# A change to a kernel

A Trainium2 kernel in raw Bass. Each change is traced through the code before it is run; then its result is given, and at the end why.

## The inputs

From the reference program:

~~~python
kernel_name = 'mk_macaron_d2_jaxref_r8_4f1001'
~~~

The reference program's inputs, by name, type and shape:

~~~text
L0_attn_hidden_states: float32 [4, 1024, 256]
L0_attn_Wq: float32 [2048, 256]
L0_attn_bq: float32 [2048]
L0_attn_Wk: float32 [512, 256]
L0_attn_bk: float32 [512]
L0_attn_Wv: float32 [512, 256]
L0_attn_bv: float32 [512]
L0_attn_Wo: float32 [256, 2048]
L0_ffn_weight: float32 [256, 256]
L0_ffn_bias: float32 [256]
L1_attn_w_qkv: float32 [256, 6144]
L1_attn_w_out: float32 [2048, 256]
L1_ffn_Wr: float32 [256, 1]
L1_ffn_br: float32 [1]
L1_ffn_W1: float32 [256, 1024]
L1_ffn_b1: float32 [1024]
L1_ffn_W2: float32 [1024, 256]
L1_ffn_b2: float32 [256]
~~~

## The kernel

This version passes the check below. Parts that the changes do not touch are left out, as marked.

~~~python
import concourse.bass as bass
from concourse import mybir
from contextlib import ExitStack
F32 = mybir.dt.float32
F32R = mybir.dt.float32r
BF16 = mybir.dt.bfloat16
ALU = mybir.AluOpType
ACT = mybir.ActivationFunctionType
AX = mybir.AxisListType
P = 128
B, S, D = 4, 1024, 256
KT = D // P
TB = S // P
NT = B * TB
H, HD = 16, 128
KVH = 4
GQ = H // KVH
CH = 512
# ... lines 19 to 23 left out
MAGIC = 1.5 * 2.0 ** 23
# ... lines 25 to 33 left out
class Shared:
    def __init__(self, nc, ctx):
        def sb(name, shape, dt):
            return ctx.enter_context(nc.sbuf_tensor(name, shape, dt))
# ... lines 38 to 52 left out
    def sem(self, name):
        self.sems.append(self.nc.alloc_semaphore(name=name))
        return self.sems[-1]
# ... lines 56 to 59 left out
def setup_phase(nc, sh, x_in, w_in, bias_in):
    with ExitStack() as ctx:
        def sb(name, shape, dt):
            return ctx.enter_context(nc.sbuf_tensor(name, shape, dt))
# ... lines 64 to 68 left out
        wq = sb("qw_int", [P, KT, D], BF16)
# ... lines 70 to 82 left out
        def _(pool):
            nc.gpsimd.memset(sh.ident[:], 0.0).then_inc(s_id, 1)
            pool.wait_ge(s_id, 1)
            nc.gpsimd.affine_select(out=sh.ident[:], in_=sh.ident[:], compare_op=ALU.not_equal, fill=1.0,
                                    base=0, pattern=[[-1, P]], channel_multiplier=1).then_inc(s_id, 1)
# ... lines 88 to 122 left out
def aggregate(nc, dve, sh, s_mv, g, n=TB, lo=0):
# ... lines 124 to 139 left out
def quant_ffn_phase(nc, sh, tag, batches):
    G = TB
    with ExitStack() as ctx:
        def sb(name, shape, dt):
            return ctx.enter_context(nc.sbuf_tensor(f"{tag}_{name}", shape, dt))
# ... lines 145 to 195 left out
        def _(pool):
# ... lines 197 to 205 left out
            def add(g):
# ... lines 207 to 221 left out
        def _(act):
            def convert(g, first):
# ... lines 224 to 227 left out
                for j in range(G + 1):
                    if j < G:
                        nc.scalar.activation(qm[:, j, :], xn[:, j, :], ACT.Copy, scale=rec[:, j:j + 1],
                                             bias=MAGIC).then_inc(s_qm, 1)
# ... lines 232 to 268 left out
def ln_rstd(nc, pool, sh, ln, g, n=TB, lo=0):
# ... lines 270 to 275 left out
PAIR = 2 * D
# ... lines 277 to 289 left out
class Plan:
    def __init__(self, begin, end, rows, chain, tail):
        self.rows = rows
        self.at, self.first, self.last = {}, {}, {}
        t = begin
        for kind, b, earliest in chain:
# ... lines 296 to 303 left out
        for kind, b in tail:
# ... lines 305 to 324 left out
    def job(self, t):
        if t not in self.at:
            return None
        kind, b, s = self.at[t]
        if s not in STEPS[kind][0]:
            return None
        name, part = STEPS[kind][0][s]
        return name, self.no[kind, b], part
# ... lines 333 to 335 left out
        if kind in HIGHS:
# ... lines 337 to 339 left out
        self.taker.append((kind in ACT_TAKES, counts[key]))
    def made(self, kind, v, part):
        return self.place[kind, v, part] + 1
class Chain:
    def __init__(self, nc, sh, sb):
        def region(name, width):
            base = nc.sbuf_base
            plain = sb(name, [P, width], F32)
# ... lines 348 to 362 left out
        self.before = sb("before", [P, P], F32)
# ... lines 364 to 375 left out
        self.zero, self.one = self.cols[:, 0:1], self.cols[:, 1:2]
        self.tiles = r1[:].rearrange("p (t d) -> p t d", t=TB)
        self.xs = r1[:, 0:2 * PAIR].rearrange("p (a d) -> p a d", a=2)
# ... lines 379 to 389 left out
    def begin(self, sh, tag, plan, ps_job, tile):
        def sem(name):
            return sh.sem(f"{tag}_{name}")
        self.plan, self.ps_job, self.tile = plan, ps_job, tile
        self.ln = Ln(sh, tag)
        self.made, self.high, self.taken, self.took = (sem(n) for n in ("made", "high", "taken", "took"))
        self.xs_set, self.w_hi, self.w_lo = sem("xs"), sem("w_hi"), sem("w_lo")
        self.q_xn, self.q_amax, self.q_sc, self.q_rec, self.q_qm, self.q_qb, self.q_bias, self.q_add = (
            sem(f"q_{n}") for n in ("xn", "amax", "scale", "rec", "qm", "qb", "bias", "add"))
        self.f_xn, self.f_dot, self.f_l, self.f_half, self.f_add, self.f_nm, self.f_e, self.f_cmp = (
            sem(f"f_{n}") for n in ("xn", "dot", "l", "half", "add", "nm", "e", "cmp"))
        self.f_part, self.f_rank, self.f_hot, self.f_sel, self.f_es, self.f_zs, self.f_zi, self.f_wt = (
            sem(f"f_{n}") for n in ("part", "rank", "hot", "sel", "es", "zs", "zi", "wt"))
        self.f_g, self.f_gh, self.f_gl, self.f_oh = (sem(f"f_{n}") for n in ("g", "gh", "gl", "oh"))
        self.f_ol = sem("f_ol")
# ... lines 405 to 427 left out
        kind, b, s = c.plan.at[t]
        for part, steps in ((W1, W1_STEPS), (W2, W2_STEPS)):
# ... lines 430 to 438 left out
def split_mlp(nc, pool, c, part, v, src):
    hi, lo = weight_unit(c, part, v)
    f, m = v // 8, v % 8 // 2
    if part == W1:
        pool.wait_ge(c.made, c.plan.made("G", f, 0) if m < 2 else c.plan.made("M1", f, m - 2))
    else:
        pool.wait_ge(c.made, c.plan.made("HX", f, 1) if m == 0 else c.plan.made("M2", f, m - 1))
    n = mlp_split(part, v)
    nc.gpsimd.tensor_tensor(hi, src, c.zero.to_broadcast([P, D]), ALU.add).then_inc(c.w_hi, 1)
    pool.wait_ge(c.w_hi, n)
    nc.gpsimd.tensor_tensor(lo, src, hi.bitcast(F32), ALU.subtract).then_inc(c.w_lo, 1)
    pool.wait_ge(c.w_lo, n)
def pool_constants(nc, pool, c, s_const):
# ... lines 452 to 454 left out
    nc.gpsimd.iota(c.r2[:, 0:P].bitcast(mybir.dt.int32), pattern=[[1, P]], base=0, channel_multiplier=0).then_inc(s_const, 1)
# ... lines 456 to 461 left out
def pool_background(nc, pool, sh, c, t):
    if t not in c.plan.at:
        return
    kind, b, s = c.plan.at[t]
# ... lines 466 to 468 left out
    if kind in QUANT:
        if s == 6:
            pool.wait_ge(c.q_xn, TB * (n + 1))
            at = c.group(b, 0, TB)
            nc.gpsimd.tensor_tensor(at, at, sh.bias_half[:].unsqueeze(1).to_broadcast([P, TB, D]), ALU.add).then_inc(c.q_bias, 1)
        if 14 <= s < 18:
# ... lines 475 to 478 left out
            nc.gpsimd.tensor_tensor(at, at, c.half, ALU.add).then_inc(c.q_add, 1)
    if kind in ROUTED and s in HALVES:
# ... lines 481 to 483 left out
        nc.gpsimd.tensor_tensor(at, c.half, at, ALU.add).then_inc(c.f_add, 1)
def act_evict(nc, act, c, t):
    if not c.plan.job(t - 1):
        return
    kind, v, part = c.plan.job(t - 1)
    if kind in ("QP", "M2", "SC"):
        return
    act.wait_ge(c.made, c.plan.made(kind, v, part))
# ... lines 492 to 498 left out
    elif kind == "R":
        nc.scalar.activation(c.row[:, part * CH:(part + 1) * CH], src[:], ACT.Copy).then_inc(c.took, 1)
# ... lines 501 to 508 left out
    else:
        if part:
            act.wait_ge(c.f_gl, 2 * v + 1)
        for j in range(4):
            last = nc.scalar.activation(c.g[:, j, :], src[:, j * P:(j + 1) * P], ACT.Gelu,
                                        bias=c.b1[:, 4 * part + j:4 * part + j + 1])
# ... lines 515 to 518 left out
def act_background(nc, act, c, t):
    if t not in c.plan.at:
        return
    kind, b, s = c.plan.at[t]
    n = c.plan.no[kind, b]
    if kind in QUANT:
        if s in (8, 10):
            if s == 8:
                act.wait_ge(c.q_rec, n + 1)
            for j in range(s // 2 * 4 - 16, s // 2 * 4 - 12):
                nc.scalar.activation(c.tiles[:, j, :], c.tiles[:, j, :], ACT.Copy, scale=c.rec[:, j:j + 1],
                                     bias=MAGIC).then_inc(c.q_qm, 1)
        if s in (9, 11):
            lo = 4 * (s == 11)
            act.wait_ge(c.q_qm, TB * n + lo + 4)
            nc.scalar.activation(c.qb[:, lo:lo + 4, :], c.tiles[:, lo:lo + 4, :], ACT.Copy, bias=-MAGIC).then_inc(c.q_qb, 1)
    if kind in ROUTED:
# ... lines 536 to 541 left out
        if s == 14:
            act.wait_ge(c.f_nm, n + 1)
            nc.scalar.activation(c.ex[:], c.logit[:], ACT.Exp, bias=c.peak[:, 0:1]).then_inc(c.f_e, 1)
# ... lines 545 to 547 left out
def dve_evict(nc, dve, sh, c, t):
    if not c.plan.job(t - 1):
        return
    kind, v, part = c.plan.job(t - 1)
    b = c.plan.at[t - 1][1]
    if kind in ACT_TAKES:
        return
    src = c.bank(kind, v, part)
    if kind in ("X", "G"):
        dve.wait_ge(c.high, c.plan.high[kind, v, part])
    else:
        dve.wait_ge(c.made, c.plan.made(kind, v, part))
# ... lines 560 to 566 left out
    elif kind == "X":
        at_ = (slice(None), v % 2, slice(None), slice(PAIR // 2 * part, PAIR // 2 * (part + 1)))
        nc.vector.tensor_tensor(c.xl[at_], src[:].rearrange("p (k t) -> p k t", k=KT), c.xh[at_].bitcast(F32),
                                ALU.subtract).then_inc(c.taken, 1)
    elif kind == "G":
        nc.vector.tensor_reduce(c.zsum[:, 0:1], src[:, D:D + TB], AX.X, ALU.add).then_inc(c.f_zs, 1)
        nc.vector.tensor_tensor(c.fl, src[:, 0:D].rearrange("p (k t) -> p k t", k=KT), c.fh.bitcast(F32),
                                ALU.subtract).then_inc(c.taken, 1)
# ... lines 575 to 578 left out
    elif kind == "M2":
        if part:
            dve.wait_ge(c.taken, c.plan.by_dve["M2", v, part - 1])
        nc.vector.tensor_tensor(c.o[:], src[:, 0:D], c.o[:] if part else c.b2[:], ALU.add).then_inc(c.taken, 1)
# ... lines 583 to 618 left out
def dve_background(nc, dve, sh, c, t):
    if t not in c.plan.at:
        return
    kind, b, s = c.plan.at[t]
# ... lines 623 to 627 left out
    if kind == "X" and 4 <= s < 8:
        part = s - 4
        if part >= 2:
            dve.wait_ge(c.made, c.plan.made("X", n, part - 2))
        for j in range(2):
            layernorm_tile(nc, sh, c.xs[:, part % 2, j * D:(j + 1) * D], c.x(b, 2 * part + j), 2 * part + j).then_inc(c.xs_set, 1)
    if kind in QUANT:
# ... lines 635 to 647 left out
    if kind in ROUTED:
# ... lines 649 to 656 left out
        if s == 9:
            dve.wait_ge(c.f_dot, TB * n + TB)
            nc.vector.tensor_scalar(c.logit[:], c.logit[:], c.br[:, 0:1], None, ALU.add).then_inc(c.f_l, 1)
# ... lines 660 to 665 left out
        if s == 26:
            dve.wait_ge(c.f_cmp, 23 * n + 23)
            nc.vector.tensor_tensor(c.part_rank[:], c.higher[:, 0], c.higher[:, 1], ALU.add).then_inc(c.f_part, 1)
            dve.wait_ge(c.f_part, n + 1)
            nc.vector.tensor_tensor(c.rank[:], c.part_rank[:], c.higher[:, 2], ALU.add).then_inc(c.f_rank, 1)
# ... lines 671 to 679 left out
        if s in (38, 40):
            i = (s - 38) // 2
            dve.wait_ge(c.f_gh, 2 * n + i + 1)
            nc.vector.tensor_tensor(c.gl[:, 4 * i:4 * i + 4, :], c.g, c.gh[:, 4 * i:4 * i + 4, :].bitcast(F32),
                                    ALU.subtract).then_inc(c.f_gl, 1)
        if s == 49:
            dve.wait_ge(c.f_oh, n + 1)
            nc.vector.tensor_tensor(c.ofl, c.o[:], c.ofh.bitcast(F32), ALU.subtract).then_inc(c.f_ol, 1)
def pe_background(nc, pe, sh, c, t):
    if not c.plan.job(t):
        return
    kind, v, part = c.plan.job(t)
# ... lines 692 to 751 left out
    last.then_inc(c.made, 1)
# ... lines 753 to 756 left out
PK = 2 * HD
KROW = 2 * PK + 2
N_STEPS = {6: 0, 8: 1, 10: 2, 12: 3}
def linear_rows():
    rows = {}
# ... lines 762 to 772 left out
        for s, part in N_STEPS.items():
            rows.setdefault(LOOP * (b - 1) + s, []).append(("N", b, part))
    return rows
def linear_attention_phase(nc, sh, c, a):
    rows = linear_rows()
# ... lines 778 to 780 left out
    made, high, by_dve = plan.made, plan.high, plan.by_dve
    kv_time = {}
    for t in range(BEGIN, END):
        for kind, v, part in rows.get(t, []):
            if kind == "KV":
                kv_time[t] = len(kv_time), v, part
    made_time = {}
    for t in range(BEGIN, END + LAG):
        for kind, v, part in rows.get(t, []):
            if kind == "MADE":
                made_time[t] = 2 * v + part
    with ExitStack() as ctx:
        def sb(name, shape, dt):
            return ctx.enter_context(nc.sbuf_tensor(f"li_{name}", shape, dt))
        def pair(name, shape):
            return sb(f"{name}_hi", shape, F32R), sb(f"{name}_lo", shape, F32R)
        def sem(name):
            return sh.sem(f"li_{name}")
        KV = KVH * HD
        xh, xl, w_raw = c.xh, c.xl, c.tiles.rearrange("p t d -> p (t d)")
        xs = sb("xn", [P, PAIR], F32)
        wh, wl = pair("wkv", [P, KT, 2 * KV])
        bkv = sb("bkv", [P, 2 * KV], F32)
        z = sb("z", [P, 3, 2 * PK], F32)
        ekk = sb("ekk", [P, 2, PK], F32)
        f = sb("f", [P, 2, CH], F32)
        ph, pl = pair("phi", [P, LAG + 1, CH])
        kvh, kvl = pair("kv", [P, TB, KROW])
        kvs = sb("kvs", [P, 2, HD], F32)
        kvTh, kvTl = pair("kvT", [P, 2, HD])
# ... lines 811 to 819 stand in the diff
        raw = sb("raw", [P, 2, D], F32)
        ps_q = [ctx.enter_context(nc.psum_tensor(f"li_ps_q{i}", [P, CH], F32)) for i in range(2)]
        ps_y = ctx.enter_context(nc.psum_tensor("li_ps_y", [P, TC, CH], F32))
        ps_job = [ctx.enter_context(nc.psum_tensor(f"li_ps_job{i}", [P, CH], F32)) for i in range(2)]
        c.begin(sh, "lc", plan, ps_job, lambda b: TB * b)
# ... lines 825 to 834 stand in the diff
        s_split = sem("split")
        block = ctx.enter_context(nc.Block())
        def q_step(t):
            return 0 <= t < END
        def y_step(t):
            return LAG <= t < END + LAG
        def x_tile_of(m, j):
# ... lines 842 to 847 left out
        def old_sums(eng, v):
            if v:
                eng.wait_ge(c.made, made("SUM", 2 * v - 1, 0))
        @block.sync
        def _(sp):
            sp.dma_start(bkv[:], a["lin_kv_b"].partition_broadcast(P)).then_inc(s_w, 16)
            sp.dma_start(w_raw, a["lin_kv_w"]).then_inc(s_w, 16)
            sp.dma_start(c.wr[:], a["router_w"].partition_broadcast(P)).then_inc(s_small, 16)
            sp.dma_start(c.br[:], a["router_b"].partition_broadcast(P)).then_inc(s_small, 16)
            sp.dma_start(c.b1[:], a["mlp_b1"]).then_inc(s_small, 16)
# ... lines 858 to 880 stand in the diff
                    sp.dma_start(raw[:, n % 2, :], mlp_source(a, part, v)).then_inc(s_raw[n % 2], 16)
                    n += 1
        @block.gpsimd
        def _(pool):
            pool_constants(nc, pool, c, s_const)
            n = 0
            def split_wq(hh):
                par = hh % 2
# ... lines 889 to 906 stand in the diff
                    pool.wait_ge(s_ph, k + 1)
                    nc.gpsimd.tensor_tensor(pl[:, k % (LAG + 1), :], f[:, k % 2, :], ph[:, k % (LAG + 1), :].bitcast(F32),
                                            ALU.subtract).then_inc(s_pl, 1)
                if y_step(t - 1):
                    m = t - 1 - LAG
                    pool.wait_ge(s_y3, m + 1)
                    x = x_tile_of(m, 3)
                    nc.gpsimd.tensor_tensor(x, ybuf[:, m % 2, :], x, ALU.add).then_inc(s_x3, 1)
# ... lines 915 to 925 stand in the diff
                for part, v in mlp_pieces(c, t):
                    pool.wait_ge(s_raw[n % 2], 16 * (n // 2) + 16)
                    split_mlp(nc, pool, c, part, v, raw[:, n % 2, :])
                    nc.gpsimd.sem_inc(s_split, 1)
                    n += 1
                if t - LOOP * (t // LOOP) == 3 and t // LOOP + 1 < B:
                    ln_rstd(nc, pool, sh, ln, t // LOOP + 1, TB, TB)
                pool_background(nc, pool, sh, c, t)
        @block.scalar
        def _(act):
            def evict(t):
                for kind, v, part in rows.get(t - 1, []):
                    if kind == "KV":
                        continue
                    act.wait_ge(c.made, made(kind, v, part))
# ... lines 941 to 944 left out
                    elif kind == "SUM":
                        g = v % KVH
                        nc.scalar.activation(kvs[:, g % 2, :], src[:, (g % 2) * HD:(g % 2 + 1) * HD], ACT.Copy).then_inc(s_kvs, 1)
                        nc.scalar.activation(mh[:, GQ * g:GQ * (g + 1), D:MW], src[:, PK:PK + 2].unsqueeze(1).to_broadcast([P, GQ, 2]),
                                             ACT.Copy).then_inc(c.high, 1)
                    elif kind == "TURN":
                        nc.scalar.activation(kvTh[:, v % 2, :], src[:, 0:HD], ACT.Copy).then_inc(c.high, 1)
                    else:
                        at = GQ * (v % KVH) + 2 * part
# ... lines 954 to 957 left out
            act.wait_ge(s_const, 7)
            for t in range(TB):
                nc.scalar.activation(kvh[:, t, 2 * PK:KROW], c.one.to_broadcast([P, 2]), ACT.Copy).then_inc(s_ones, 1)
                nc.scalar.activation(kvl[:, t, 2 * PK:KROW], c.zero.to_broadcast([P, 2]), ACT.Copy).then_inc(s_ones, 1)
            act.wait_ge(s_small, 64)
            for t in range(BEGIN, plan.end):
                evict(t)
# ... lines 965 to 975 stand in the diff
                    act.wait_ge(s_y, t - LAG + 1)
                    nc.scalar.activation(norm[:], ps_y[:, :, D], ACT.Copy, bias=ATT_EPS).then_inc(s_norm, 1)
                if t - 1 in kv_time:
                    k, v, i = kv_time[t - 1]
                    act.wait_ge(c.taken, by_dve["KV", v, i])
                    nc.scalar.activation(ekk[:, k % 2, :], z[:, k % 3, 0:PK], ACT.Relu, scale=-1.0).then_inc(s_ek, 1)
                    act.wait_ge(s_ek, 2 * k + 1)
                    nc.scalar.activation(ekk[:, k % 2, :], ekk[:, k % 2, :], ACT.Exp, scale=-1.0).then_inc(s_ek, 1)
                if t - 2 in kv_time:
                    k, v, i = kv_time[t - 2]
                    act.wait_ge(s_phik, k + 1)
                    if i == 0:
                        old_sums(act, v)
                    nc.scalar.activation(kvh[:, i, 0:2 * PK], z[:, k % 3, :], ACT.Copy).then_inc(s_kvh, 1)
                if q_step(t):
                    act.wait_ge(s_f, t + 1)
                    nc.scalar.activation(ph[:, t % (LAG + 1), :], f[:, t % 2, :], ACT.Copy).then_inc(s_ph, 1)
                if y_step(t):
                    m = t - LAG
                    act.wait_ge(s_rn, m + 1)
# ... lines 996 to 1005 stand in the diff
        @block.vector
        def _(dve):
            def evict(t):
                for kind, v, part in rows.get(t - 1, []):
                    src = c.bank(kind, v, part)
                    if kind == "KV":
                        k = kv_time[t - 1][0]
# ... lines 1013 to 1019 stand in the diff
                    dve.wait_ge(c.high, high[kind, v, part])
                    if kind == "N":
                        at = (slice(None), v % 2, slice(None), slice(2 * P * part, 2 * P * (part + 1)))
                        nc.vector.tensor_tensor(xl[at], src[:].rearrange("p (k t) -> p k t", k=KT), xh[at].bitcast(F32),
                                                ALU.subtract).then_inc(c.taken, 1)
                    elif kind == "SUM":
                        at = (slice(None), slice(GQ * (v % KVH), GQ * (v % KVH + 1)), slice(D, MW))
                        nc.vector.tensor_tensor(ml[at], src[:, PK:PK + 2].unsqueeze(1).to_broadcast([P, GQ, 2]),
                                                mh[at].bitcast(F32), ALU.subtract).then_inc(c.taken, 1)
                    elif kind == "TURN":
                        nc.vector.tensor_tensor(kvTl[:, v % 2, :], src[:, 0:HD], kvTh[:, v % 2, :].bitcast(F32),
                                                ALU.subtract).then_inc(c.taken, 1)
                    else:
                        at = (slice(None), slice(GQ * (v % KVH) + 2 * part, GQ * (v % KVH) + 2 * part + 2), slice(0, D))
                        nc.vector.tensor_tensor(ml[at], src[:].rearrange("p (a d) -> p a d", a=2), mh[at].bitcast(F32),
                                                ALU.subtract).then_inc(c.taken, 1)
            def normalise(t):
                b, s = t // LOOP + 1, t % LOOP
                if b >= B:
# ... lines 1039 to 1047 left out
                if s + 1 in N_STEPS:
# ... lines 1049 to 1051 left out
                    if part:
                        dve.wait_ge(c.made, made("N", b, part - 1))
                    elif b:
                        dve.wait_ge(c.made, made("N", b - 1, 3))
                    for j in range(2):
                        layernorm_tile(nc, sh, xs[:, j * D:(j + 1) * D], sh.x[:, b * TB + 2 * part + j, :],
                                       TB + 2 * part + j).then_inc(s_xs, 1)
            dve.wait_ge(s_wh, 1)
            nc.vector.tensor_tensor(wl[:].rearrange("p a b -> p (a b)"), w_raw, wh[:].rearrange("p a b -> p (a b)").bitcast(F32), ALU.subtract).then_inc(s_wl, 1)
            dve.wait_ge(s_small, 64)
            dve.wait_ge(s_const, 7)
            for t in range(BEGIN, plan.end):
                evict(t)
                dve_evict(nc, dve, sh, c, t)
                if t - 2 in kv_time:
                    k = kv_time[t - 2][0]
                    dve.wait_ge(s_ek, 2 * k + 2)
                    zk = z[:, k % 3, 0:PK]
# ... lines 1070 to 1076 stand in the diff
                    dve.wait_ge(s_norm, m + 1)
                    if m:
                        dve.wait_ge(s_y3, m)
                    nc.vector.reciprocal(rnorm[:], norm[:]).then_inc(s_rn, 1)
                    dve.wait_ge(s_rn, m + 1)
# ... lines 1082 to 1092 stand in the diff
        def _(pe):
            def job(kind, v, part):
                out = claim(pe, c, kind, v, part)
                if kind == "N":
                    pe.wait_ge(s_xs, TB * v + 2 * part + 2)
                    for j in range(2):
                        for k in range(KT):
                            last = nc.tensor.transpose(out[:, k * 2 * P + j * P:k * 2 * P + (j + 1) * P],
                                                       xs[:, j * D + k * P:j * D + (k + 1) * P], sh.ident[:])
                elif kind == "KV":
                    b, p = divmod(v, 2)
                    if p == 0 and part == 0:
                        pe.wait_ge(c.taken, by_dve["N", b, 3])
                    ts, ws = slice(part * P, (part + 1) * P), slice(p * 2 * PK, (p + 1) * 2 * PK)
                    for k in range(KT):
                        last = split3(nc, out[:], xh[:, b % 2, k, ts], xl[:, b % 2, k, ts], wh[:, k, ws], wl[:, k, ws],
# ... lines 1109 to 1115 stand in the diff
                                      start=(t == 0), stop=(t == TB - 1))
                elif kind == "TURN":
                    pe.wait_ge(s_kvs, v + 1)
# ... lines 1119 to 1125 stand in the diff
            pe.wait_ge(s_wl, 1)
# ... lines 1127 to 1134 stand in the diff
                    for k in range(KT):
                        ws = slice(k * HD, (k + 1) * HD)
# ... lines 1137 to 1145 stand in the diff
                    pe.wait_ge(s_pl, m + 1)
                    if m % 4 == 0:
                        pe.wait_ge(c.taken, by_dve["MADE", m // LOOP * KVH + head // GQ, head // 2 % 2])
                    for j in range(TC):
                        if m and j < 3:
                            pe.wait_ge(s_x, 3 * (m - 1) + j + 1)
                        elif m:
                            pe.wait_ge(s_y3, m)
                        ts = slice(j * P, (j + 1) * P)
# ... lines 1155 to 1160 stand in the diff
XS = 3
def head_jobs(u):
    own, nxt, last = 0 <= u < UNITS, u + 1 < UNITS, u >= 1
    if u < 0:
        return [(0, "K", 0, 0, False), (1, "K", 0, 1, False), (4, "V", 0, 0, False), (5, "Q", 0, 0, False),
                (6, "V", 0, 1, False), (7, "Q", 0, 1, False)]
    rows = []
    if nxt:
        rows += [(0, "K", u + 1, 0, False), (1, "K", u + 1, 1, False)]
    if u % 2 == 0 and own and u:
        rows += [(1, "V", u // 2, 1, True)]
    if last:
        rows += [(2, "Y", u - 1, 0, False), (3, "Y", u - 1, 1, False)]
    if u % 2 == 0 and own:
        rows += [(4, "V", u // 2, 2, False)]
    if nxt:
        rows += [(5, "Q", u + 1, 0, False)]
    if u % 2 == 0 and own:
        rows += [(5, "V", u // 2, 3, True)]
    if last:
        rows += [(6, "Y", u - 1, 2, False)]
    if u % 2 and nxt:
        rows += [(6, "V", (u + 1) // 2, 0, True)]
    if last:
        rows += [(7, "Y", u - 1, 3, False)]
    if nxt:
        rows += [(7, "Q", u + 1, 1, False)]
    return rows
def attention_rows(heads, t):
    rows = []
# ... lines 1191 to 1195 left out
def attention_phase(nc, sh, c, a, out):
# ... lines 1197 to 1201 left out
    made, high, by_dve, by_act = plan.made, plan.high, plan.by_dve, plan.by_act
    w_in = a["attn_w"]
    with ExitStack() as ctx:
        def sb(name, shape, dt):
            return ctx.enter_context(nc.sbuf_tensor(f"at_{name}", shape, dt))
        def pair(name, shape):
            return sb(f"{name}_hi", shape, F32R), sb(f"{name}_lo", shape, F32R)
        def sem(name):
            return sh.sem(f"at_{name}")
# ... lines 1211 to 1215 left out
        kh, kl = pair("k", [P, 2, S])
        vh, vl = pair("v", [P, TB, 3, HD])
# ... lines 1218 to 1227 left out
        s_spill, s_back = sem("spill"), sem("back")
        s_raw = [sem(f"raw{i}") for i in range(RING)]
        s_wh, s_split = [sem(f"wh{i}") for i in range(4)], sem("split")
        s_w = [sem(f"w{i}") for i in range(4)]
        s_score, s_max, s_exp, s_rinv = (sem(n) for n in ("score", "max", "exp", "rinv"))
        s_pT, s_ph, s_pl = (sem(n) for n in ("pT", "ph", "pl"))
        s_o, s_oh, s_ol = (sem(n) for n in ("o", "oh", "ol"))
        s_out = sem("out")
# ... lines 1236 to 1238 left out
        def ready(dve, kind, b):
            if kind == "QB" and b == 3:
                dve.wait_ge(s_back, 16)
            if kind == "FB":
                dve.wait_ge(c.taken, by_dve["Y", b * H + H - 1, 3])
# ... lines 1244 to 1268 left out
        def _(sp):
            ov = out.rearrange("(t p) d -> p t d", p=P)
            def store(b, lo, hi):
                sp.dma_start(ov[:, b * TB + lo:b * TB + hi, :], c.group(b, lo, hi)).then_inc(s_out, 16)
            sp.dma_start(ov[:, 3 * TB:4 * TB, :], sh.x[:, XS * TB:, :]).then_inc(s_spill, 16)
            n = 0
            for t in range(plan.begin, plan.end):
                for part, v in pieces(t):
                    if n >= RING:
                        sp.wait_ge(s_split, n - RING + 1)
                    sp.dma_start(raw[:, n % RING, :], piece_source(part, v)).then_inc(s_raw[n % RING], 16)
                    n += 1
                for b in range(B - 1):
                    if t == plan.last["FB", b]:
                        sp.wait_ge(c.taken, by_dve["SC", plan.no["FB", b], 3])
                        store(b, 0, TB)
                if t == plan.last["FB", 0] + 1:
                    sp.wait_ge(s_spill, 16)
                    sp.wait_ge(s_out, 16)
                    sp.dma_start(c.group(3, 0, TB), ov[:, 3 * TB:4 * TB, :]).then_inc(s_back, 16)
            for j in range(TB // 2):
                sp.wait_ge(c.taken, by_dve["SC", plan.no["FB", 3], j])
                store(3, 2 * j, 2 * j + 2)
            sp.wait_ge(s_out, 16 * (B - 1 + TB // 2))
        @block.gpsimd
        def _(pool):
# ... lines 1295 to 1297 left out
            def split(part, v):
# ... lines 1299 to 1304 left out
                if part == WV:
                    hi, lo = (w[:, :, (v % 2) * HD:(v % 2 + 1) * HD] for w in (wvh, wvl))
                    src, none = src.rearrange("p (k d) -> p k d", k=KT), nil3
                    if v >= 2:
                        pool.wait_ge(c.made, made("V", v // 2 - 1, 3))
                else:
                    at = min(part, 2)
                    hi, lo = wh[:, at, :], wl[:, at, :]
                    if v >= 1:
                        kind, last = {WK: ("K", 1), WQ: ("Q", 1), WO: ("Y", 3)}[part]
                        pool.wait_ge(c.made, made(kind, v - 1, last))
                nc.gpsimd.tensor_tensor(hi, src, none, ALU.add).then_inc(s_wh[part], 1)
                pool.wait_ge(s_wh[part], v + 1)
                nc.gpsimd.tensor_tensor(lo, src, hi.bitcast(F32), ALU.subtract).then_inc(s_w[part], 1)
# ... lines 1319 to 1326 left out
        def _(act):
# ... lines 1328 to 1331 left out
            def job_high(u, slot, late=False):
                for at, kind, v, part, behind in heads[u]:
                    if kind == "Y" or behind != late or slot not in (None, at + late):
                        continue
                    act.wait_ge(c.made, made(kind, v, part))
                    src = c.bank(kind, v, part)[:]
                    if kind == "K":
                        nc.scalar.activation(kh[:, v % 2, part * CH:(part + 1) * CH], src, ACT.Copy).then_inc(c.high, 1)
                    elif kind == "Q":
                        nc.scalar.activation(qh[:, part * CH:(part + 1) * CH], src, ACT.Copy, scale=SC).then_inc(c.high, 1)
# ... lines 1342 to 1375 left out
        def _(dve):
            def probT_low(u, i, half):
                dve.wait_ge(s_ph, 2 * TB * u + 2 * i + half + 1)
                at = (slice(None), i // TC, slice(4 * half, 4 * half + 4), slice((i % TC) * P, (i % TC + 1) * P))
                nc.vector.tensor_tensor(pl[at], ps_t[:], ph[at].bitcast(F32), ALU.subtract).then_inc(s_pl, 1)
            def job_low(u, slot, late=False):
                for at, kind, v, part, behind in heads[u]:
# ... lines 1383 to 1385 left out
                    if kind == "Y":
                        dve.wait_ge(c.made, made(kind, v, part))
# ... lines 1388 to 1395 left out
                    if kind == "K":
                        at_ = (slice(None), v % 2, slice(part * CH, (part + 1) * CH))
                        nc.vector.tensor_tensor(kl[at_], src, kh[at_].bitcast(F32), ALU.subtract).then_inc(c.taken, 1)
                    elif kind == "Q":
                        at_ = (slice(None), slice(part * CH, (part + 1) * CH))
                        nc.vector.scalar_tensor_tensor(ql[at_], src, SC, qh[at_].bitcast(F32), ALU.mult,
                                                       ALU.subtract).then_inc(c.taken, 1)
                    else:
                        nc.vector.tensor_tensor(head_pair(vl, v, part), src.rearrange("p (t a d) -> p t a d", t=2, a=2),
                                                head_pair(vh, v, part).bitcast(F32), ALU.subtract).then_inc(c.taken, 1)
            def out_low(u, half):
                dve.wait_ge(s_oh, 2 * u + half + 1)
                nc.vector.tensor_tensor(ol[:], ps_o[:], oh[:].bitcast(F32), ALU.subtract).then_inc(s_ol, 1)
# ... lines 1409 to 1444 left out
        def _(pe):
            def job(u, slot):
                for at, kind, v, part, _ in heads[u]:
                    if slot not in (None, at):
                        continue
                    out = claim(pe, c, kind, v, part)[:]
                    if kind in ("K", "Q"):
                        wpart, xpar = {"K": WK, "Q": WQ}[kind], v // H % 2
                        if part == 0:
                            pe.wait_ge(s_w[wpart], v + 1)
                        if kind == "K" and part == 0 and v % H == 0 and v:
                            pe.wait_ge(c.taken, by_dve["X", v // H, 3])
                        for k in range(KT):
                            last = split3(nc, out, wh[:, wpart, k * HD:(k + 1) * HD], wl[:, wpart, k * HD:(k + 1) * HD],
                                          xh[:, xpar, k, part * CH:(part + 1) * CH], xl[:, xpar, k, part * CH:(part + 1) * CH],
                                          start=(k == 0), stop=(k == KT - 1))
                    elif kind == "V":
                        xpar = 2 * v // H % 2
                        if part == 0:
                            pe.wait_ge(s_w[WV], 2 * v + 2)
                        for j in range(2):
                            ts = slice((2 * part + j) * P, (2 * part + j + 1) * P)
                            for k in range(KT):
                                last = split3(nc, out[:, j * 2 * HD:(j + 1) * 2 * HD], xh[:, xpar, k, ts], xl[:, xpar, k, ts],
                                              wvh[:, k, :], wvl[:, k, :], start=(k == 0), stop=(k == KT - 1))
                    else:
                        if part % 2 == 0:
                            pe.wait_ge(s_ol, 2 * v + part // 2 + 1)
                        if part == 0:
                            pe.wait_ge(s_w[WO], v + 1)
                        for j in range(2):
                            at_ = slice((2 * (part % 2) + j) * P, (2 * (part % 2) + j + 1) * P)
                            last = split3(nc, out[:, j * D:(j + 1) * D], oh[:, at_], ol[:, at_],
                                          wh[:, 2, :], wl[:, 2, :], start=True, stop=True)
                    last.then_inc(c.made, 1)
# ... lines 1480 to 1515 left out
            for t in range(plan.begin, plan.end):
# ... lines 1517 to 1539 left out
                job(u, slot)
                pe_background(nc, pe, sh, c, t)
def build(nc, a, out):
    with ExitStack() as ctx:
        sh = Shared(nc, ctx)
        setup_phase(nc, sh, a["x"], a["ffn_w"], a["ffn_b"])
        quant_ffn_phase(nc, sh, "qa", 2)
        c = Chain(nc, sh, lambda name, shape, dt: ctx.enter_context(nc.sbuf_tensor(f"ch_{name}", shape, dt)))
# ... lines 1548 to 1550 left out
def kernel(**inputs):
    import numpy as np
    import concourse.bacc as bacc
    from concourse.bass_utils import run_bass_kernel_spmd as run
    def tr(name):
        return np.asarray(inputs[name])
    pairs = [(name, slice(p * 2 * HD, (p + 1) * 2 * HD)) for p in range(2) for name in "kv"]
    kv_w = np.concatenate([tr(f"L0_attn_W{name}")[at] for name, at in pairs])
    arrays = {
        "x": tr("L0_attn_hidden_states").reshape(B * S, D),
        "ffn_w": tr("L0_ffn_weight"),
# ... lines 1562 to 1570 stand in the diff
        "mlp_w1": tr("L1_ffn_W1").reshape(KT, P, DFF).transpose(1, 0, 2).reshape(P, KT * DFF),
        "mlp_b1": tr("L1_ffn_b1").reshape(FT, P).T,
        "mlp_w2": tr("L1_ffn_W2").reshape(FT, P, D).transpose(1, 0, 2).reshape(P, FT * D),
        "mlp_b2": tr("L1_ffn_b2"),
        "attn_w": np.concatenate([
            tr("L1_attn_w_qkv").reshape(KT, P, 3, H, HD)[:, :, [1, 0, 2]].transpose(3, 1, 2, 0, 4)
            .reshape(H, P, 3 * KT * HD),
            tr("L1_attn_w_out").reshape(H, P, D)], axis=2),
    }
    arrays = {k: np.ascontiguousarray(v) for k, v in arrays.items()}
    nc = bacc.Bacc("TRN2", target_bir_lowering=False, num_devices=1, dynamic_dma_scratch_size=1024)
    aps = {k: nc.dram_tensor(k, v.shape, mybir.dt.from_np(v.dtype), kind="ExternalInput").ap()
           for k, v in arrays.items()}
    out = nc.dram_tensor("out", (B * S, D), F32, kind="ExternalOutput").ap()
    build(nc, aps, out)
    r = run(nc, [arrays], core_ids=[0])
    return r.results[0]["out"].reshape(B, S, D)
~~~

## The check

Each version is built for the chip and then run in the instruction-level simulator with its race detector on. The run must end, and the outputs must be finite and agree with the reference within bounds. A version can fail by a data race, a semaphore race, a deadlock, NaN or inf, wrong values, a read of memory that it has not written, or a refusal by the build. The simulator fills memory that was never written with NaN and refuses most reads of bytes that still belong to an earlier tile.

## Change 1, to the kernel above

~~~diff
--- before.py
+++ after.py
@@ -811,9 +811,12 @@
         mh, ml = pair("m", [P, H, MW])
         wo_raw = sb("wo_raw", [P, CH], F32)
         woh, wol = pair("wo", [P, CH])
-        wq_raw = sb("wq_raw", [P, 2, KT * HD + 1], F32)
+        wq_raw = sb("wq_raw", [P, 2, KT * HD], F32)
         wqh, wql = pair("wq", [P, 2, KT * HD])
-        bias = sb("bias", [P, 2, 2], F32)
+        wq_kept = nc.dram_tensor("li_wq_kept", (H, 2, P, KT * HD), F32).ap()
+        wo_kept = nc.dram_tensor("li_wo_kept", (2 * KVH, 2, P, CH), F32).ap()
+        bias_in = sb("bias_in", [P, H], F32)
+        bias = sb("bias", [P, 2, H], F32)
         norm = sb("norm", [P, TC], F32)
         rnorm = sb("rnorm", [P, TC], F32)
         ybuf = sb("ybuf", [P, 2, D], F32)
@@ -825,10 +828,12 @@
         c.first_x = 0
         ln = Ln(sh, "li")
         s_const, s_small, s_w, s_wh, s_wl, s_ones = (sem(n) for n in ("const", "small", "w", "wh", "wl", "ones"))
-        s_xs, s_ek, s_phik, s_kvh, s_kl, s_vl, s_kvs = (sem(n) for n in ("xs", "ek", "phik", "kvh", "kl", "vl", "kvs"))
+        s_xs, s_ek, s_phik, s_kvh, s_kl, s_kvs = (sem(n) for n in ("xs", "ek", "phik", "kvh", "kl", "kvs"))
         s_wo, s_woh, s_wol = (sem(n) for n in ("wo", "woh", "wol"))
         s_wq = [sem("wq0"), sem("wq1")]
-        s_wqh, s_wql, s_bias = (sem(n) for n in ("wqh", "wql", "bias"))
+        s_wqh, s_wql, s_bias_in, s_bias = (sem(n) for n in ("wqh", "wql", "bias_in", "bias"))
+        s_wq_kept, s_wq_back = ([sem(f"{n}{i}") for i in range(2)] for n in ("wq_kept", "wq_back"))
+        s_wo_kept, s_wo_back = sem("wo_kept"), sem("wo_back")
         s_q, s_uq, s_eq, s_f, s_ph, s_pl, s_y, s_norm, s_rn, s_x, s_y3, s_x3 = (sem(n) for n in (
             "q", "uq", "eq", "f", "ph", "pl", "y", "norm", "rn", "x", "y3", "x3"))
         s_raw = [sem("raw0"), sem("raw1")]
@@ -858,23 +863,55 @@
             sp.dma_start(c.b2[:], a["mlp_b2"].partition_broadcast(P)).then_inc(s_small, 16)
             def load_wq(hh):
                 if hh >= 2:
-                    sp.wait_ge(s_bias, 2 * (hh - 1))
-                sp.dma_start(wq_raw[:, hh % 2, :], a["lin_q_w"][hh % H, :, :]).then_inc(s_wq[hh % 2], 16)
+                    sp.wait_ge(s_wql, hh - 1)
+                sp.dma_start(wq_raw[:, hh % 2, :], a["lin_q_w"][hh, :, :]).then_inc(s_wq[hh % 2], 16)
+            def keep_wq(hh):
+                sp.wait_ge(s_wql, hh + 1)
+                sp.dma_start(wq_kept[hh, 0], wqh[:, hh % 2, :].bitcast(F32)).then_inc(s_wq_kept[hh % 2], 16)
+                sp.dma_start(wq_kept[hh, 1], wql[:, hh % 2, :].bitcast(F32)).then_inc(s_wq_kept[hh % 2], 16)
+            def fetch_wq(hh):
+                if hh == H:
+                    sp.wait_ge(s_wq_kept[0], 32 * (H // 2))
+                    sp.wait_ge(s_wq_kept[1], 32 * (H // 2))
+                sp.wait_ge(s_q, 2 * hh - 2)
+                sp.dma_start(wqh[:, hh % 2, :].bitcast(F32), wq_kept[hh % H, 0]).then_inc(s_wq_back[hh % 2], 16)
+                sp.dma_start(wql[:, hh % 2, :].bitcast(F32), wq_kept[hh % H, 1]).then_inc(s_wq_back[hh % 2], 16)
             def load_wo(i):
                 if i >= 1:
                     sp.wait_ge(s_wol, i)
                 g, j = i // 2 % KVH, i % 2
                 sp.dma_start(wo_raw[:], a["lin_out_w"][g, :, j * CH:(j + 1) * CH]).then_inc(s_wo, 16)
+            def keep_wo(i):
+                sp.wait_ge(s_wol, i + 1)
+                sp.dma_start(wo_kept[i, 0], woh[:].bitcast(F32)).then_inc(s_wo_kept, 16)
+                sp.dma_start(wo_kept[i, 1], wol[:].bitcast(F32)).then_inc(s_wo_kept, 16)
+            def fetch_wo(i):
+                if i == 2 * KVH:
+                    sp.wait_ge(s_wo_kept, 32 * 2 * KVH)
+                sp.wait_ge(c.made, made("MADE", (i - 1) // 2, (i - 1) % 2))
+                sp.dma_start(woh[:].bitcast(F32), wo_kept[i % (2 * KVH), 0]).then_inc(s_wo_back, 16)
+                sp.dma_start(wol[:].bitcast(F32), wo_kept[i % (2 * KVH), 1]).then_inc(s_wo_back, 16)
             load_wq(0)
+            sp.dma_start(bias_in[:], a["lin_q_b"]).then_inc(s_bias_in, 16)
             load_wq(1)
             load_wo(0)
-            wo, n = 1, 0
+            n = 0
             for t in range(BEGIN, plan.end):
-                if t % 2 == 0 and t >= 0 and t // 2 + 2 < B * H:
-                    load_wq(t // 2 + 2)
-                if t - 1 in made_time and wo < 2 * KVH * B:
-                    load_wo(wo)
-                    wo += 1
+                if t % 2 == 0 and 0 <= t < 2 * H:
+                    keep_wq(t // 2)
+                for hh in ((t // 2 + 2,) if t >= 0 and t % 2 == 0 else ()) + ((H,) if t == 2 * H - 2 else ()):
+                    if hh < H:
+                        load_wq(hh)
+                    elif t != 2 * H - 4 and hh < B * H:
+                        fetch_wq(hh)
+                if t - 1 in made_time:
+                    i = made_time[t - 1]
+                    if i < 2 * KVH:
+                        keep_wo(i)
+                    if i + 1 < 2 * KVH:
+                        load_wo(i + 1)
+                    elif i + 1 < 2 * KVH * B:
+                        fetch_wo(i + 1)
                 for part, v in mlp_pieces(c, t):
                     if n >= 2:
                         sp.wait_ge(s_split, n - 1)
@@ -889,18 +926,16 @@
                 pool.wait_ge(s_wq[par], 16 * (hh // 2) + 16)
                 if hh >= 2:
                     pool.wait_ge(s_q, 2 * hh - 2)
-                nc.gpsimd.tensor_tensor(wqh[:, par, :], wq_raw[:, par, 0:KT * HD], c.zero.to_broadcast([P, KT * HD]),
+                    pool.wait_ge(s_wq_kept[par], 32 * (hh // 2))
+                nc.gpsimd.tensor_tensor(wqh[:, par, :], wq_raw[:, par, :], c.zero.to_broadcast([P, KT * HD]),
                                         ALU.add).then_inc(s_wqh, 1)
                 pool.wait_ge(s_wqh, hh + 1)
-                nc.gpsimd.tensor_tensor(wql[:, par, :], wq_raw[:, par, 0:KT * HD], wqh[:, par, :].bitcast(F32),
+                nc.gpsimd.tensor_tensor(wql[:, par, :], wq_raw[:, par, :], wqh[:, par, :].bitcast(F32),
                                         ALU.subtract).then_inc(s_wql, 1)
-            def take_bias(hh):
-                par = hh % 2
-                if hh >= 2:
-                    pool.wait_ge(s_f, 2 * hh - 2)
-                b = wq_raw[:, par, KT * HD:]
-                nc.gpsimd.tensor_tensor(bias[:, par, 0:1], c.zero, b, ALU.subtract).then_inc(s_bias, 1)
-                nc.gpsimd.tensor_tensor(bias[:, par, 1:2], b, c.one, ALU.add).then_inc(s_bias, 1)
+            pool.wait_ge(s_bias_in, 16)
+            nc.gpsimd.tensor_tensor(bias[:, 0, :], c.zero.to_broadcast([P, H]), bias_in[:], ALU.subtract).then_inc(s_bias, 1)
+            nc.gpsimd.tensor_tensor(bias[:, 1, :], bias_in[:], c.one.to_broadcast([P, H]), ALU.add).then_inc(s_bias, 1)
+            split_wq(0)
             for t in range(BEGIN, plan.end):
                 if q_step(t - 1):
                     k = t - 1
@@ -915,11 +950,11 @@
                 if t - 3 in kv_time:
                     k, v, i = kv_time[t - 3]
                     pool.wait_ge(s_kvh, k + 1)
-                    nc.gpsimd.tensor_tensor(kvl[:, i, 0:PK], z[:, k % 3, 0:PK], kvh[:, i, 0:PK].bitcast(F32),
+                    nc.gpsimd.tensor_tensor(kvl[:, i, 0:2 * PK], z[:, k % 3, :], kvh[:, i, 0:2 * PK].bitcast(F32),
                                             ALU.subtract).then_inc(s_kl, 1)
-                if -2 <= t and t // 2 + 1 < B * H:
-                    (take_bias if t % 2 else split_wq)(t // 2 + 1)
-                if t + 1 in made_time:
+                if t % 2 == 0 and 0 <= t < 2 * H - 2:
+                    split_wq(t // 2 + 1)
+                if made_time.get(t + 1, 2 * KVH) < 2 * KVH:
                     i = made_time[t + 1]
                     pool.wait_ge(s_woh, i + 1)
                     nc.gpsimd.tensor_tensor(wol[:], wo_raw[:], woh[:].bitcast(F32), ALU.subtract).then_inc(s_wol, 1)
@@ -965,11 +1000,11 @@
                 act_evict(nc, act, c, t)
                 if q_step(t):
                     act.wait_ge(s_q, t + 1)
-                    act.wait_ge(s_bias, 2 * (t // 2 + 1))
+                    act.wait_ge(s_bias, 2)
                     if t >= 2:
                         act.wait_ge(s_pl, t - 1)
                     nc.scalar.activation(f[:, t % 2, :], ps_q[t % 2][:], ACT.Relu, scale=-1.0,
-                                         bias=bias[:, t // 2 % 2, 0:1]).then_inc(s_uq, 1)
+                                         bias=bias[:, 0, t // 2 % H:t // 2 % H + 1]).then_inc(s_uq, 1)
                     act.wait_ge(s_uq, t + 1)
                     nc.scalar.activation(f[:, t % 2, :], f[:, t % 2, :], ACT.Exp, scale=-1.0).then_inc(s_eq, 1)
                 if y_step(t):
@@ -996,10 +1031,11 @@
                     if m >= 2:
                         act.wait_ge(s_x3, m - 1)
                     nc.scalar.activation(ybuf[:, m % 2, :], ps_y[:, 3, 0:D], ACT.Copy, scale=rnorm[:, 3:4]).then_inc(s_y3, 1)
-                if t + 1 in made_time:
+                if made_time.get(t + 1, 2 * KVH) < 2 * KVH:
                     i = made_time[t + 1]
                     act.wait_ge(s_wo, 16 * i + 16)
                     if i:
+                        act.wait_ge(s_wo_kept, 32 * i)
                         act.wait_ge(c.made, made("MADE", (i - 1) // 2, (i - 1) % 2))
                     nc.scalar.activation(woh[:], wo_raw[:], ACT.Copy).then_inc(s_woh, 1)
                 act_background(nc, act, c, t)
@@ -1013,7 +1049,6 @@
                         dve.wait_ge(c.made, made(kind, v, part))
                         if k >= 3:
                             dve.wait_ge(s_kl, k - 2)
-                            dve.wait_ge(s_vl, k - 2)
                         at = v % 2 * 2 * PK
                         nc.vector.tensor_tensor(z[:, k % 3, :], src[:], bkv[:, at:at + 2 * PK], ALU.add).then_inc(c.taken, 1)
                         continue
@@ -1070,7 +1105,7 @@
                     nc.vector.scalar_tensor_tensor(zk, zk, 1.0, ekk[:, k % 2, :], ALU.add, ALU.max).then_inc(s_phik, 1)
                 if q_step(t):
                     dve.wait_ge(s_eq, t + 1)
-                    nc.vector.scalar_tensor_tensor(f[:, t % 2, :], ps_q[t % 2][:], bias[:, t // 2 % 2, 1:2], f[:, t % 2, :],
+                    nc.vector.scalar_tensor_tensor(f[:, t % 2, :], ps_q[t % 2][:], bias[:, 1, t // 2 % H:t // 2 % H + 1], f[:, t % 2, :],
                                                    ALU.add, ALU.max).then_inc(s_f, 1)
                 if y_step(t):
                     m = t - LAG
@@ -1082,11 +1117,6 @@
                     for j in range(3):
                         x = x_tile_of(m, j)
                         nc.vector.scalar_tensor_tensor(x, ps_y[:, j, 0:D], rnorm[:, j:j + 1], x, ALU.mult, ALU.add).then_inc(s_x, 1)
-                if t - 3 in kv_time:
-                    k, v, i = kv_time[t - 3]
-                    dve.wait_ge(s_kvh, k + 1)
-                    nc.vector.tensor_tensor(kvl[:, i, PK:2 * PK], z[:, k % 3, PK:], kvh[:, i, PK:2 * PK].bitcast(F32),
-                                            ALU.subtract).then_inc(s_vl, 1)
                 normalise(t)
                 dve_background(nc, dve, sh, c, t)
         @block.tensor
@@ -1109,7 +1139,6 @@
                                       start=(k == 0), stop=(k == KT - 1))
                 elif kind == "SUM":
                     pe.wait_ge(s_kl, TB * (v // 2 + 1))
-                    pe.wait_ge(s_vl, TB * (v // 2 + 1))
                     ds = slice((v % 2) * HD, (v % 2 + 1) * HD)
                     for t in range(TB):
                         last = split3(nc, out[:, 0:PK + 2], kvh[:, t, ds], kvl[:, t, ds], kvh[:, t, PK:], kvl[:, t, PK:],
@@ -1119,7 +1148,11 @@
                     last = nc.tensor.transpose(out[:, 0:HD], kvs[:, v % 2, :], sh.ident[:])
                 else:
                     pe.wait_ge(c.taken, by_dve["TURN", v, 0])
-                    pe.wait_ge(s_wol, 2 * v + part + 1)
+                    i = 2 * v + part
+                    if i < 2 * KVH:
+                        pe.wait_ge(s_wol, i + 1)
+                    else:
+                        pe.wait_ge(s_wo_back, 32 * (i - 2 * KVH + 1))
                     last = split3(nc, out[:], kvTh[:, v % 2, :], kvTl[:, v % 2, :], woh[:], wol[:], start=True, stop=True)
                 last.then_inc(c.made, 1)
             pe.wait_ge(s_ones, 2 * TB)
@@ -1127,8 +1160,10 @@
             pe.wait_ge(s_const, 7)
             for t in range(BEGIN, plan.end):
                 if q_step(t):
-                    if t % 2 == 0:
+                    if t % 2 == 0 and t // 2 < H:
                         pe.wait_ge(s_wql, t // 2 + 1)
+                    elif t % 2 == 0:
+                        pe.wait_ge(s_wq_back[t // 2 % 2], 32 * (t // 2 // 2 - H // 2 + 1))
                     if t >= 2:
                         pe.wait_ge(s_f, t - 1)
                     ts = slice((t % 2) * CH, (t % 2 + 1) * CH)
@@ -1137,9 +1172,6 @@
                         last = split3(nc, ps_q[t % 2][:], wqh[:, t // 2 % 2, ws], wql[:, t // 2 % 2, ws],
                                       xh[:, t // LOOP % 2, k, ts], xl[:, t // LOOP % 2, k, ts], start=(k == 0), stop=(k == KT - 1))
                     last.then_inc(s_q, 1)
-                for kind, v, part in rows.get(t, []):
-                    job(kind, v, part)
-                pe_background(nc, pe, sh, c, t)
                 if y_step(t):
                     m = t - LAG
                     head = m // 2 % H
@@ -1155,6 +1187,9 @@
                         last = split3(nc, ps_y[:, j, 0:MW], ph[:, m % (LAG + 1), ts], pl[:, m % (LAG + 1), ts],
                                       mh[:, head, :], ml[:, head, :], start=True, stop=True)
                     last.then_inc(s_y, 1)
+                for kind, v, part in rows.get(t, []):
+                    job(kind, v, part)
+                pe_background(nc, pe, sh, c, t)
 UNITS = B * H
 RING = 4
 SLOTS = TB * UNITS
@@ -1562,9 +1597,8 @@
         "ffn_b": tr("L0_ffn_bias"),
         "lin_kv_w": kv_w.reshape(2 * KVH * HD, KT, P).transpose(2, 1, 0).reshape(P, KT * 2 * KVH * HD),
         "lin_kv_b": np.concatenate([tr(f"L0_attn_b{name}")[at] for name, at in pairs]),
-        "lin_q_w": np.concatenate([
-            tr("L0_attn_Wq").reshape(H, HD, KT, P).transpose(0, 3, 2, 1).reshape(H, P, KT * HD),
-            tr("L0_attn_bq").reshape(H, HD, 1)], axis=2),
+        "lin_q_w": tr("L0_attn_Wq").reshape(H, HD, KT, P).transpose(0, 3, 2, 1).reshape(H, P, KT * HD),
+        "lin_q_b": tr("L0_attn_bq").reshape(H, HD).T,
         "lin_out_w": tr("L0_attn_Wo").reshape(D, KVH, GQ, HD).transpose(1, 3, 2, 0).reshape(KVH, HD, GQ * D),
         "router_w": tr("L1_ffn_Wr").reshape(D),
         "router_b": tr("L1_ffn_br"),
~~~

### Trace

1. The hunks in order, with H=16, KT=2, HD=128, P=128.
 - Buffers: `wq_raw` narrows from 257 to 256 columns. DRAM `wq_kept` and `wo_kept` are new. `bias_in` is [P,16] and `bias` becomes [P,2,16].
 - Semaphores: `s_vl` goes; `s_bias_in`, `s_wq_kept[2]`, `s_wq_back[2]`, `s_wo_kept`, `s_wo_back` come.
 - Sync queue: `keep_wq`, `fetch_wq`, `keep_wo`, `fetch_wo`, and new loop conditions.
 - Pool: bias prepared once, `split_wq(0)` before the loop, splits only for heads 0..15, one full `kvl` subtract, `wol` only for i<8.
 - Scalar: bias column by head, `woh` only for i<8 with a kept wait.
 - Vector: its half of `kvl` goes, with the `s_vl` wait; the bias column changes.
 - Tensor: waits choose between split and fetched weights; y moves ahead of the jobs.
 - Host: `lin_q_w` and `lin_q_b` are separated.

2. Bias. Are its bytes written before use? `bias_in` is loaded with +16, and pool waits `s_bias_in, 16`. Two pool operations write planes 0 and 1, giving `s_bias`=2. Scalar waits `s_bias, 2`; vector reads plane 1 after `s_eq`, which follows scalar's wait. The column `t // 2 % H` is the head. `lin_q_b` is (16,128) transposed to (128,16), matching the tile. The order between the writes of `c.zero` and `c.one` and these earlier pool reads rests on the left-out part of `pool_constants`, so it stays undecided.

3. Removed `s_vl`. Pool's `kvl[:, i, 0:2 * PK]` subtract follows `s_kvh, k+1`. Scalar increments that after `s_phik` and after reading z, so the first half of z is final; the second half was final at the KV eviction. Vector reuses z slot k%3 only after `s_kl, k-2`, which now covers both halves. SUM waits `s_kl, TB * (v // 2 + 1)`, again both halves. The earlier batch's readers are covered by `old_sums` before `kvh`. All SBUF operands, legal for GpSimd.

4. First trips of wq. `split_wq(0)` needs `s_wq[0]`=16, and load 0 is issued first. At t=0 sync runs `keep_wq(0)` (needs `s_wql`>=1), then `load_wq(2)` (needs `s_wql`>=1). Pool at t=0 splits head 1; at t=2 it splits head 2 after `s_wq[0]`>=32, `s_q`>=2 and `s_wq_kept[0]`>=32. So `keep_wq(0)` has finished reading slot 0 before the overwrite. Pool's last trip is t=28, hh=15, with `s_wq_kept[1]`>=32*7=224, meaning heads 1,3,...,13 are kept. Head 15 itself cannot be in that count.

5. The handover. At t=28, `t // 2 + 2` is 16: not below H, and `t != 2 * H - 4` is false, so nothing is fetched. At t=30 sync first runs `keep_wq(15)`: it waits `s_wql, 16` and issues DMAs that read `wqh[:, 1, :]` and `wql[:, 1, :]`, each adding 16 to `s_wq_kept[1]`. Then the tuple is `(17,) + (16,)`, in that order.

6. What does `fetch_wq(17)` wait for? The test `if hh == H` is false for 17, so the two kept waits are skipped. Only `sp.wait_ge(s_q, 32)` stands, which says PE steps 30 and 31 have read slot 1. Then `sp.dma_start(wqh[:, hh % 2, :].bitcast(F32), ...)` writes slot 17%2=1, the very bytes that `keep_wq(15)` reads. Is there another path from completion of that keep to this write?
 - Pool waits on `s_wq_kept[1]` only up to 224, in the split of 15, before the keep exists.
 - PE steps 30 and 31 wait on `s_wql` and `s_f`, neither following the keep's completion.
 - The wait for 256 on `s_wq_kept[1]` sits in `fetch_wq(16)`, later in the same tuple.
 So none of the printed waits orders them.

7. Could the common queue order them? Both are issued from sync. The Trainium skill's DMA page says that nothing orders DMAs across the 16 engines, that completion is not FIFO per issuing engine, and that the ordering an author has is the completion semaphore. It does say a later descriptor's completion on one engine's queue implies that an earlier one has finished reading; that speaks of one ring, not the whole pair of transfers. The new DMA's writes can start while the earlier one's reads are not known to be complete, so the pair is read against unordered write. In time, PE steps 30 and 31 probably outlast the keep, so the values may well come out right, but the order is not established.

8. Is the DRAM source of `fetch_wq(17)`, `wq_kept[1]`, complete? Pool's split of 3 waited `s_wq_kept[1]`>=32, and sync later waited for `s_wql` 4 and above. That closes it.

9. Later wq trips. `fetch_wq(16)` waits 256 on both kept semaphores, and PE at t=32 waits `s_wq_back[0]`>=32*(8-8+1)=32. `fetch_wq(18)` waits `s_q`>=34, behind PE step 32, which consumed the first 32; increments of one semaphore do not mix. At hh=63, PE t=126 waits `s_wq_back[1]`>=32*(31-8+1)=768, and odd fetches 17..63 are 24, giving 768.

10. wo. `keep_wo(i)` waits `s_wol, i+1`; scalar waits `s_wo_kept, 32*i` and MADE i-1 before overwriting `woh`, and `wol` follows through `s_woh`. `fetch_wo(8)` waits 256, all eight keeps, before writing. Here the kept wait does precede the first fetch, unlike step 6. PE waits `s_wo_back` 32 for i=8. These close.

11. Hang. Sync's fetch at t waits for PE step t+1, further than a plain load. Whether a MADE on two adjacent steps or an MLP piece needs sync's remaining work at t depends on `linear_rows` and `mlp_pieces`, which are left out; not decided. PE's y step ahead of the jobs uses `s_pl`, `s_x`, `s_y3` and `by_dve` of earlier steps, so the printed lines show no cycle there.

12. Operands and space. The bitcast to F32 on the SBUF side of each DMA avoids a cast on the sync queue; the words kept are those the F32R writes produced. SBUF grows by 64+112-8=168 bytes per partition, small.

13. Weighing. The one fault that printed lines establish is at t=30: `fetch_wq(17)` overwrites `wqh`/`wql` slot 1 while `keep_wq(15)` has no awaited completion. It exists on every schedule as a missing order, whatever the timing. The constant order in step 2 and the hang in step 11 are only open questions. The forecast is a data race in SBUF.

Verdict before the run: it fails with a data race (chance of passing: 20 in 100).

### Result

The version passed the check. It also gave the right result on a Trainium2 chip.

## Why change 1 passed

A near version read memory that it had not written, or went out of bounds:

~~~text
RuntimeError: Attempt to read data for sbuf tensor li_wo_hi_rounded_392 (id: 81) accessed memory that's potentially conflicting with
  - li_wo_hi (line 794, 
~~~

From that version to this one:

~~~diff
--- before.py
+++ after.py
@@ -810,14 +810,8 @@
         kvTh, kvTl = pair("kvT", [P, 2, HD])
         mh, ml = pair("m", [P, H, MW])
-        def landing(name, shape):
-            base = nc.sbuf_base
-            plain = sb(name, shape, F32)
-            return plain, nc.alloc_sbuf_tensor_at(f"li_{name}_rounded", shape, F32R, offset=base)
         wo_raw = sb("wo_raw", [P, CH], F32)
-        woh_in, woh = landing("wo_hi", [P, CH])
-        wol_in, wol = landing("wo_lo", [P, CH])
+        woh, wol = pair("wo", [P, CH])
         wq_raw = sb("wq_raw", [P, 2, KT * HD], F32)
-        wqh_in, wqh = landing("wq_hi", [P, 2, KT * HD])
-        wql_in, wql = landing("wq_lo", [P, 2, KT * HD])
+        wqh, wql = pair("wq", [P, 2, KT * HD])
         wq_kept = nc.dram_tensor("li_wq_kept", (H, 2, P, KT * HD), F32).ap()
         wo_kept = nc.dram_tensor("li_wo_kept", (2 * KVH, 2, P, CH), F32).ap()
@@ -881,6 +875,6 @@
                     sp.wait_ge(s_wq_kept[1], 32 * (H // 2))
                 sp.wait_ge(s_q, 2 * hh - 2)
-                sp.dma_start(wqh_in[:, hh % 2, :], wq_kept[hh % H, 0]).then_inc(s_wq_back[hh % 2], 16)
-                sp.dma_start(wql_in[:, hh % 2, :], wq_kept[hh % H, 1]).then_inc(s_wq_back[hh % 2], 16)
+                sp.dma_start(wqh[:, hh % 2, :].bitcast(F32), wq_kept[hh % H, 0]).then_inc(s_wq_back[hh % 2], 16)
+                sp.dma_start(wql[:, hh % 2, :].bitcast(F32), wq_kept[hh % H, 1]).then_inc(s_wq_back[hh % 2], 16)
             def load_wo(i):
                 if i >= 1:
@@ -896,6 +890,6 @@
                     sp.wait_ge(s_wo_kept, 32 * 2 * KVH)
                 sp.wait_ge(c.made, made("MADE", (i - 1) // 2, (i - 1) % 2))
-                sp.dma_start(woh_in[:], wo_kept[i % (2 * KVH), 0]).then_inc(s_wo_back, 16)
-                sp.dma_start(wol_in[:], wo_kept[i % (2 * KVH), 1]).then_inc(s_wo_back, 16)
+                sp.dma_start(woh[:].bitcast(F32), wo_kept[i % (2 * KVH), 0]).then_inc(s_wo_back, 16)
+                sp.dma_start(wol[:].bitcast(F32), wo_kept[i % (2 * KVH), 1]).then_inc(s_wo_back, 16)
             load_wq(0)
             sp.dma_start(bias_in[:], a["lin_q_b"]).then_inc(s_bias_in, 16)
~~~

The riskiest new lines are the fetches, where a DMA refills tiles the engines used to write. One tile serves both writers: `woh, wol = pair("wo", [P, CH])`, written by the scalar copy and later through `woh[:].bitcast(F32)`. `fetch_wo` waits for the MADE job that last read them, and for 256 on `s_wo_kept` at i=8; PE waits `s_wo_back`.

The near version had a second tensor over the same bytes. DMA wrote `li_wo_hi`, while PE read `li_wo_hi_rounded`. Its message names exactly those two, so the deciding rule, from the message, is that the simulator refuses a read under one name that may conflict with another name's bytes. The refused read is likely a MADE matmul after a fetch.

At t=30 the tightest spot is `keep_wq(15)` reading slot 1 before `fetch_wq(17)` writes it, with no completion wait between. Both are issued from sync over the same 128 partitions, and fetch first waits `s_q` >= 32. The DMA page says a later descriptor's completion on one engine's queue means an earlier one has finished reading. That fits this read-then-write pair; on one engine an unordered case it warns of is reading what was just written, and across engines it says that nothing orders DMAs. The checker accepted it; one good chip run agrees but does not prove it.

The trace in hindsight. Step 7 went wrong. It cited that "a later descriptor's completion on one engine's queue implies that an earlier one has finished reading", then set it aside as "one ring, not the whole pair of transfers". It assumed, unchecked, that the two transfers could meet across engines. `wqh[:, hh % 2, :]` is the same 128-partition slice in `keep_wq(15)` and `fetch_wq(17)`, both issued from sync, so each partition's read and later write likely share an engine's queue; the page prints its partition split for writes to 128 partitions, so for the reads of `keep_wq` it is inferred. Step 13 then turned the missing semaphore wait into a missing order "on every schedule". Step 6's own finding stands: no printed semaphore wait separates the pair, and the passing version has that gap.

Step 12 was right that the bitcast avoids a cast on the sync queue, but never asked under which tensor name the fetched bytes are read, which is what the near version got wrong. The counts 224, 256, 768 and 168 bytes recount correctly.

To carry over. When a DMA refills a tile an earlier DMA read out, distinguish write-after-read on the same engine's queue and partitions from read-after-write before calling a race; the completion semaphore remains the order that the page gives an author. When a DMA starts writing a tile engines also write, check that it is read under the same tensor name, with only a bitcast view.
